# A change to a kernel

A Trainium2 kernel in raw Bass. Each change is traced through the code before it is run; then its result is given, and at the end why.

## The inputs

From the reference program:

~~~python
kernel_name = 'mk_metaformer_d1_conv_nchw256_r2_66d7ad'
_drawn_inputs = setup_inputs
def setup_inputs(seed: int=0):
    np.random.seed(seed)
    _w = jnp.asarray
    def _rec_inputs():
        import jax
        import jax.numpy as jnp
        _gk = jax.random.key(seed)
        x = -0.000125 + 0.9999 * jax.random.normal(jax.random.fold_in(_gk, 1), (32, 128, 32, 32), jnp.float32)
        return x
    x = _rec_inputs()
    def _L0_conv_setup():
        import jax, jax.numpy as jnp
        from jax import lax
        import numpy as np
        K = 3
        PAD = 1
        STRIDE = 1
        key = jax.random.key(seed)
        ks = jax.random.split(key, 6)
        b, c, h, w = (32, 128, 32, 32)
        dim = 128
        x = jax.random.normal(ks[0], (b, c, h, w), dtype=jnp.float32)
        w1 = jax.random.normal(ks[1], (dim * K * K, dim), dtype=jnp.float32) * 0.02
        b1 = jax.random.normal(ks[2], (dim * K * K,), dtype=jnp.float32) * 0.02
        w2 = jax.random.normal(ks[3], (dim * K * K, dim), dtype=jnp.float32) * 0.02
        b2 = jax.random.normal(ks[4], (dim * K * K,), dtype=jnp.float32) * 0.02
        bias = jnp.zeros((dim,), dtype=jnp.float32)
        return {'x': x, 'w1': w1, 'b1': b1, 'w2': w2, 'b2': b2, 'bias': bias}
    _L0_conv_all = _L0_conv_setup()
    _L0_conv_in = {k: v for k, v in _L0_conv_all.items() if k in ('w1', 'b1', 'w2', 'b2', 'bias')}
    del _L0_conv_all
    def _L0_ffn_setup():
        import jax, jax.numpy as jnp
        import numpy as np
        TOP_K = 2
        key = jax.random.key(seed)
        ks = jax.random.split(key, 4)
        B, L, D, H, E = (8, 2048, 128, 512, 8)
        s = 0.02
        return {'x': jax.random.normal(ks[0], (B, L, D), jnp.float32), 'Wg': jax.random.normal(ks[1], (D, E), jnp.float32) * s, 'bg': jnp.zeros((E,), jnp.float32), 'W1': jax.random.normal(ks[2], (E, D, H), jnp.float32) * s, 'b1': jnp.zeros((E, H), jnp.float32), 'W2': jax.random.normal(ks[3], (E, H, D), jnp.float32) * s, 'b2': jnp.zeros((E, D), jnp.float32)}
    _L0_ffn_all = _L0_ffn_setup()
    _L0_ffn_in = {k: v for k, v in _L0_ffn_all.items() if k in ('Wg', 'bg', 'W1', 'b1', 'W2', 'b2')}
    del _L0_ffn_all
    return {'x': x, 'L0_conv_w1': _L0_conv_in['w1'], 'L0_conv_b1': _L0_conv_in['b1'], 'L0_conv_w2': _L0_conv_in['w2'], 'L0_conv_b2': _L0_conv_in['b2'], 'L0_conv_bias': _L0_conv_in['bias'], 'L0_ffn_Wg': _L0_ffn_in['Wg'], 'L0_ffn_bg': _L0_ffn_in['bg'], 'L0_ffn_W1': _L0_ffn_in['W1'], 'L0_ffn_b1': _L0_ffn_in['b1'], 'L0_ffn_W2': _L0_ffn_in['W2'], 'L0_ffn_b2': _L0_ffn_in['b2']}
def setup_inputs(seed=0):
    import zlib
    import numpy as np
    out = dict(_drawn_inputs(seed))
    spreads = {'L0_conv_bias': (0.0, 0.33),
     'L0_ffn_bg': (0.0, 0.741),
     'L0_ffn_b1': (0.0, 0.8),
     'L0_ffn_b2': (0.0, 0.467)}
    factors = {'L0_ffn_Wg': 3.31, 'L0_ffn_W1': 6.1, 'L0_ffn_W2': 5.562}
    for name, (base, spread) in spreads.items():
        noise = np.random.default_rng([zlib.crc32(name.encode()), seed]).standard_normal(out[name].shape)
        drawn = base * np.exp(spread * noise) if base else spread * noise
        out[name] = jnp.asarray(drawn.astype(out[name].dtype))
    for name, factor in factors.items():
        out[name] = (out[name] * factor).astype(out[name].dtype)
    return out
~~~

## The kernel

This version passes the check below. Parts that the changes do not touch are left out, as marked.

~~~python
from contextlib import ExitStack
import concourse.bass as bass
from concourse import mybir
ALU = mybir.AluOpType
ACT = mybir.ActivationFunctionType
AX_X = mybir.AxisListType.X
F32 = mybir.dt.float32
F16 = mybir.dt.float16
BF16 = mybir.dt.bfloat16
I32 = mybir.dt.int32
U32 = mybir.dt.uint32
P = 128
# ... lines 13 to 19 left out
class Chain:
    def __init__(self, eng, sem, per_round):
        self.eng, self.sem, self.per_round, self.base, self.n = eng, sem, per_round, 0, 0
    def begin(self, n):
        self.base, self.n = n * self.per_round, 0
    def begin_at(self, base):
        self.base, self.n = base, 0
    def mark(self, ins):
        self.n += 1
        ins.then_inc(self.sem, 1)
    def wait(self):
        self.eng.wait_ge(self.sem, self.base + self.n)
    def link(self, ins):
        self.mark(ins)
        self.wait()
    def end(self):
        assert self.n == self.per_round, (self.n, self.per_round)
def conv_moe_block(nc, x, conv_w1, conv_b1, conv_w2, conv_b2, conv_bias, Wg, bg, W1, b1, W2, b2, out):
    NIMG, C, HH, WW = x.shape
    PIX = HH * WW
    NBLK = PIX // P
    NTOK = NIMG * PIX
    E, D, H = W1.shape
# ... lines 43 to 46 left out
    NU, NB2 = NIMG // 2, 2 * NBLK
# ... lines 48 to 53 left out
    DVE_TAPS = [k for k in range(TAPS) if k not in PE_TAPS]
    taps_pe = (PE_TAPS + (MORE,), PE_TAPS)
    taps_dve = ([k for k in DVE_TAPS if k != MORE], DVE_TAPS)
    NPAIR = E * (E - 1) // 2
# ... lines 58 to 61 left out
    NREG = max(NUP, NPAIR - NUP)
    T = 2 * P
    TB = T // P
    CAP = NTOK + 2 * T
    OFF = [a * (2 * E - a - 1) // 2 for a in range(E - 1)]
    NT = (NTOK + NPAIR * (T - 1)) // T
    NT_COLS = -(-NT // P)
    KS = 32
    QF = (NIMG // 2) * KS
# ... lines 71 to 74 left out
    assert NT + QF < JUMP
    assert 4 * NBLK == KS and KS >= NPAIR and PIX == 4 * QTR
    RW = D + 5
    W_LO, W_HI, ID, NMR, RSTD = range(D, D + 5)
    O_1H, O_1L, O_2, O_B2 = 0, H, 2 * H, 4 * H
    EW = 4 * H + D
    RING = 12
# ... lines 82 to 87 stand in the diff
    x_v = x.rearrange("n c h w -> n c (h w)")
    out_v = out.rearrange("n c h w -> n c (h w)")
    row = lambda v, n: v.rearrange("(a n) -> a n", a=1)
    with ExitStack() as ctx:
        def sb(name, shape, dt=F32, held=ctx):
            return held.enter_context(nc.sbuf_tensor(name, shape, dt))
        def psum(name, cols):
            return ctx.enter_context(nc.psum_tensor(name, [P, cols], F32))
        def sem(name):
            return ctx.enter_context(nc.semaphore(name))
# ... lines 98 to 100 left out
        ident = sb("ident", [P, P])
# ... lines 102 to 107 left out
        pair_base = sb("pair_base", [P, NPAIR])
        tile_no = sb("tile_no", [P, NT_COLS])
        pad_rows = sb("pad_rows", [P, TB, RW])
# ... lines 111 to 130 left out
        psA = psum("psA", 1024)
# ... lines 132 to 135 left out
        R_CNT, R_TAP = NB2 * NPAIR, (NB2 + 1) * NPAIR
        assert R_TAP + 4 * TAPS <= 512 and NB2 * G <= 512
        psVar, psConv = psV[:, 0:HALF], psV[:, HALF:2 * HALF]
        s_load = sem("weights_loaded")
        s_stage = sem("stage_loaded")
        s_const = sem("constants_made")
        s_ones, s_centre = sem("ones_made"), sem("centre_w_made")
        s_high2 = sem("w2_high")
        s_b2, s_b1 = sem("b2_loaded"), sem("b1_negated")
        s_high, s_low = sem("weights_high"), sem("weights_low")
        s_shift = sem("w1_centred")
        s_setup_pe = sem("setup_products")
        s_setup_act, s_setup_low = sem("setup_act"), sem("setup_low")
        pool16_ready = sem("pool16_ready")
        s_setup_dve = sem("setup_dve")
        x_in = [sem(f"x_in{j}") for j in range(4)]
        xc_ready, sq_ready, var_ready, ln_ready, sd_ready = map(sem, ("xc_ready", "sq_ready", "var_ready", "ln_ready", "sd_ready"))
        l_ready, sum_ready = sem("l_ready"), sem("sum_ready")
        tap_ready, z_ready, ez_ready, taps_ready, diag_ready, conv_ready = map(
            sem, ("tap_ready", "z_ready", "ez_ready", "taps_ready", "diag_ready", "conv_ready"))
        cv_ready, x_used, x1_ready = map(sem, ("cv_ready", "x_used", "x1_ready"))
        tok_ready, stat_ready, ssq_ready, tln_ready, rstd_ready, kept = map(
            sem, ("tok_ready", "stat_ready", "ssq_ready", "tln_ready", "rstd_ready", "kept"))
        lg_ready, gap_ready, e2_ready, pairs_ready, rank_ready, idx_ready = map(
            sem, ("lg_ready", "gap_ready", "e2_ready", "pairs_ready", "rank_ready", "idx_ready"))
# ... lines 161 to 167 stand in the diff
        xT_ready, xh_done, xl_done, h_ready, g_done, hi_dve, hi_act, lo_done, y_ready, ya_done, yt_done = map(
            sem, ("xT_ready", "xh_done", "xl_done", "h_ready", "g_done", "hi_dve", "hi_act", "lo_done", "y_ready",
                  "ya_done", "yt_done"))
        ye_in = [sem(f"ye_in{j}") for j in range(4)]
        yT_ready, o_ready = sem("yT_ready"), sem("o_ready")
        o_out = [sem(f"o_out{j}") for j in range(4)]
        yq_in = [sem(f"yq_in{c}") for c in range(4)]
        oq_out = [sem(f"oq_out{c}") for c in range(4)]
        oq_done = sem("oq_done")
# ... lines 177 to 183 left out
        rstd, nmr = ([sb(f"{n}{p}", [P, NB2]) for p in range(2)] for n in ("rstd", "nmr"))
        lg, lg2, eq, sc, m1h, m2h, mh = (sb(n, [P, NB2, E]) for n in ("lg", "lg2", "eq", "sc", "m1h", "m2h", "mh"))
        m1, m2, s1, s2, gap, den, wa, flag, idf = (sb(n, [P, NB2]) for n in ("m1", "m2", "s1", "s2", "gap", "den", "wa", "flag", "idf"))
        gaps, e2 = (sb(n, [P, NB2, 2]) for n in ("gaps", "e2"))
        pairs = sb("pairs", [P, NB2, NPAIR], BF16)
        by2, by4, by8, by16 = (sb(f"pairs_by{n}", [P, NB2 // n, NPAIR], BF16) for n in (2, 4, 8, 16))
        pos = sb("pos", [P, NB2, NPAIR])
        hist = sb("hist", [P, (NU + 1) * NPAIR])
        idx = [sb(f"idx{p}", [P, NB2], I32) for p in range(3)]
        zero28 = sb("zero28", [P, NPAIR])
        cw_flat = cw[:, :, :].rearrange("p a k -> p (a k)")
        up_to, new, tend, jump = (cw_flat[:, a:a + n] for a, n in ((0, QF + KS), (QF + KS, QF), (2 * QF + KS, QF), (3 * QF + KS, QF)))
        base_i = sb("base_i", [P, NPAIR], I32)
        tp, tst, trow, ta, tb_, tt1, down_, tq, over = (sb(n, [P, NT_COLS]) for n in ("tp", "tst", "trow", "ta", "tb", "tt1", "grows_down", "queue_at", "over"))
        tq_i = sb("tq_i", [P, NT_COLS], I32)
# ... lines 199 to 205 stand in the diff
        sq = sb("sq", [P, PIX], held=phase_a)
        lnv = sb("lnv", [P, PIX], held=phase_a)
        sd = sb("sd", [P, PIX], held=phase_a)
        seen, spare = lnv[:, 0:NU * NPAIR], lnv[:, QF:QF + NU * NPAIR].bitcast(I32)
        sel = lnv[:, QF:2 * QF]
        lp = [sb(f"lp{j}", [P, PH, PW], held=phase_a) for j in range(4)]
        x1 = [sb(f"x1_{j}", [P, PIX], held=phase_a) for j in range(4)]
        diag = [sb(f"diag{k}", [P, len(taps_pe[k]), P], held=phase_a) for k in range(2)]
        cv = [sb(f"cv{k}", [P, PIX], held=phase_a) for k in range(2)]
        rows = [sb(f"rows{p}", [P, NB2, RW], held=phase_a) for p in range(3)]
        turn_w = sb("turn_w", [P, P + G], held=phase_a)
# ... lines 217 to 222 stand in the diff
        xh = [sb(f"xh{q}", [P, T], F16) for q in range(4)]
        xl = [sb(f"xl{q}", [P, T], F16) for q in range(4)]
        g = [sb(f"g{side}", [P, HS * T]) for side in range(2)]
        gh = [[sb(f"gh{side}{q}", [P, HS * T], F16) for q in range(2)] for side in range(2)]
        gl = [[sb(f"gl{side}{q}", [P, HS * T], F16) for q in range(2)] for side in range(2)]
        ya = [sb(f"ya{q}", [P, TB, 2 * D]) for q in range(4)]
        yt = [sb(f"yt{r}", [P, TB, D]) for r in range(RING)]
        yq = [sb(f"yq{c}", [P, 2, D]) for c in range(4)]
        oq = [sb(f"oq{c}", [P, QTR]) for c in range(4)]
        ye = [sb(f"ye{j}", [P, NBLK, D]) for j in range(4)]
# ... lines 233 to 236 left out
        spread = lambda t: t[:, :].unsqueeze(2).broadcast_to([P, NB2, E])
        per_blk = lambda t, n: t[:, :].unsqueeze(1).broadcast_to([P, NB2, n])
        FIRST, LAST = 6, NU - 2
        class Step:
# ... lines 241 to 243 left out
            def on(self, stage):
                return not self.fixed or 0 <= 2 * self.t + self.r - (stage - 1) < NU
# ... lines 246 to 257 left out
        LAST_STEPS = [Step(s // 2, s % 2) for s in range(NU, NU + 3)]
# ... lines 259 to 275 left out
        def pad(eng, k):
# ... lines 277 to 283 left out
            eng.dma_start(rows_dram[bass.ds(first, T), :].rearrange("(p b) f -> p b f", b=TB), pad_rows[:, :, :]).then_inc(padded, 16)
        block = ctx.enter_context(nc.Block())
        @block.sync
        def _(sp):
            for free in oq_out:
                sp.sem_inc(free, 16)
            sp.sem_inc(oq_done, 2)
            def load(n, q):
                sp.dma_start(xb[q][:, :], x_v[n] if isinstance(n, int) else x_v[bass.ds(n, 1)].rearrange("a c m -> (a c) m")).then_inc(x_in[q], 16)
# ... lines 293 to 301 left out
            ):
                sp.dma_start(dst, src).then_inc(s_load, 16)
            for j in range(1, 4):
                load(j, j)
            sp.dma_start(stage_2, W2.rearrange("e (s p) d -> p e s d", p=P)).then_inc(s_stage, 16)
            sp.wait_ge(s_const, 1)
            b2_flat = b2.rearrange("(a e) d -> a (e d)", a=1)
            sp.dma_start(b2st[0:1, :], b2_flat).then_inc(s_b2, 16)
            sp.dma_start(b2st[32:33, :], b2_flat).then_inc(s_b2, 16)
            sp.wait_ge(s_low, 1)
            sp.dma_start(stage_1, W1.rearrange("e d h -> d e h")).then_inc(s_stage, 16)
            with sp.Fori(0, NIMG // 4 - 1, 1) as t:
                for j in range(4):
                    sp.wait_ge(x_used, 4 * t + j + 1)
                    load(4 * t + j + 4, j)
            sp.wait_ge(tab_ready, 1)
            for k in range(NPAIR // 2 + 1):
                pad(sp, k)
# ... lines 320 to 328 stand in the diff
                sp.dma_start(yq[c][:, :, :], y_img[bass.ds(n, 1), :, 2 * c:2 * c + 2, :].rearrange("a p b d -> (a p) b d")).then_inc(yq_in[c], 16)
            def store_quarter(c, n):
                sp.dma_start(out_v[bass.ds(n, 1), :, c * QTR:(c + 1) * QTR].rearrange("a c m -> (a c) m"), oq[c][:, :]).then_inc(oq_out[c], 16)
            def load_image(n):
                j = n % 4
                sp.dma_start(ye[j][:, :, :], y_img[n]).then_inc(ye_in[j], 16)
            def turnover(j, r, t):
                if not isinstance(j, int) or j < NT:
                    first = sp.value_load(tab[0:1, j:j + 1] if isinstance(j, int) else tab[0:1, bass.ds(j, 1)], min_val=0, max_val=NREG * CAP)
                sp.wait_ge(y_out[r], 16 * TB * t)
# ... lines 339 to 342 left out
                if not isinstance(j, int) or 0 <= j - lag < NQ:
                    sp.wait_ge(oq_done, j - lag + 3)
                    store_quarter(c, n)
                c, n = (r - Q_SP) % 4, 3 * t + (r - Q_SP) // 4
                if not isinstance(j, int) or 0 <= j - Q_SP < NQ:
                    if not isinstance(j, int) or j - Q_SP >= 4:
                        sp.wait_ge(xT_ready, j - Q_SP + Q_PE)
                    load_quarter(c, n)
# ... lines 351 to 361 stand in the diff
                    sp.wait_ge(y_out[r], 16 * TB * t)
                    load_rows(first, r)
            for j in range(Q_SP, Q_SP + RING):
                turnover(j, j % RING, j // RING)
            with sp.Fori(Q_SP // RING + 1, ROUNDS, 1) as t:
                for r in range(RING):
                    turnover(RING * t + r, r, t)
            for j in range(RING * ROUNDS, NT + RING):
                turnover(j, j % RING, j // RING)
                if j - RING == NT - 1 - NB2 // TB:
# ... lines 372 to 375 left out
            for j in range(4):
                sp.wait_ge(o_out[j], 16)
                sp.wait_ge(oq_out[j], 16 + 16 * (NQ // 4))
        @block.gpsimd
        def _(pool):
            gp = nc.gpsimd
            gp.memset(ones[:, :], 1.0)
            gp.memset(mean_w[:, :], 1.0 / C)
            gp.memset(eps_c[:, :], LN_C_EPS).then_inc(s_ones, 1)
            pool.wait_ge(s_ones, 1)
            gp.affine_select(out=ident[:, :], in_=ones[:, :], compare_op=ALU.is_equal, fill=0.0, base=0,
                             pattern=[[-1, P]], channel_multiplier=1).then_inc(s_ones, 1)
            gp.memset(b2st[:, :], 0.0).then_inc(s_const, 1)
            for j in range(4):
                gp.memset(lp[j][:, :, :], 0.0)
            gp.memset(ones_b[:, :], 1.0)
# ... lines 392 to 397 stand in the diff
            for p, pair in enumerate((0, 1, NU - 1)):
                gp.iota(rows[p][:, :, ID].rearrange("p (k b) -> p k b", k=2).bitcast(I32), [[PIX, 2], [1, NBLK]], base=(2 * pair - 4) * PIX,
                        channel_multiplier=NBLK)
            gp.memset(pad_rows[:, :, :], 0.0)
            gp.iota(desc[:, :], [[-1, E]], base=E, channel_multiplier=0, allow_small_or_imprecise_dtypes=True)
            gp.iota(tile_no[:, :], [[P, NT_COLS]], base=0, channel_multiplier=1, allow_small_or_imprecise_dtypes=True)
            gp.iota(pair_base[:, :], [[1, NPAIR]], base=0, channel_multiplier=0,
                    allow_small_or_imprecise_dtypes=True).then_inc(s_const, 1)
            pool.wait_ge(s_const, 2)
            gp.iota(pad_rows[:, :, ID].bitcast(I32), [[0, TB]], base=NTOK, channel_multiplier=1)
            gp.affine_select(out=tri[:, :], in_=ones[:, :], compare_op=ALU.is_gt, fill=0.0, base=0,
                             pattern=[[1, P]], channel_multiplier=-1).then_inc(s_const, 1)
# ... lines 410 to 414 left out
            def scatter(p):
# ... lines 416 to 420 left out
                for b in range(NB2):
                    gp.indirect_dma_start(rows_dram, bass.IndirectOffsetOnAxis(ap=idx[p][:, b:b + 1].bitcast(U32), axis=0),
                                          rows[p][:, b, :], None).then_inc(rows_out[2 * p + b // NBLK if p < 2 else 4], 16)
            with pool.Fori(0, NU // 2 - 1, 1) as t:
# ... lines 425 to 428 left out
            def normalise(j, r, t):
                q = r % 4
                pool.wait_ge(row_in[r % RING], 16 * (t + r // RING + 1))
                if not isinstance(j, int) or j >= 4:
                    pool.wait_ge(xT_ready, j - 3)
                pool.sem_inc(row_seen, 1)
                for b in range(TB):
                    last = gp.tensor_scalar(xn[q][:, b, :], rt[r % RING][:, b, 0:D], rt[r % RING][:, b, RSTD:RSTD + 1],
                                            rt[r % RING][:, b, NMR:NMR + 1], ALU.mult, ALU.add)
                last.then_inc(xn_done, 1)
            def finish(j, r):
                pool.wait_ge(ya_done, 2 * j + 2)
                gp.tensor_tensor(yt[r][:, :, :], ya[r % 4][:, :, 0:D], ya[r % 4][:, :, D:2 * D], ALU.add).then_inc(yt_done, 1)
                pool.reg_alu(tiles, tiles, 1, ALU.add)
                pool.wait_ge(s_const, 3)
                pool.wait_ge(yt_done, tiles)
# ... lines 445 to 451 stand in the diff
                finish(j, j)
            with pool.Fori(1, ROUNDS - 1, 1) as t:
                for r in range(RING):
                    normalise(RING * t + r + AHEAD, r + AHEAD, t)
                    finish(RING * t + r, r)
            for j in range(RING * (ROUNDS - 1), NT):
                if j + AHEAD < NT:
                    normalise(j + AHEAD, (j + AHEAD) % RING, (j + AHEAD) // RING)
                finish(j, j % RING)
        @block.scalar
        def _(act):
            sc_ = nc.scalar
            act.wait_ge(s_ones, 1)
            sc_.add_instruction(mybir.InstLoadActFuncSet(name=nc.get_next_instruction_name(), act_func_set_id=EXP_LN_TABLES, ins=[], outs=[]))
            def high_taps(n):
                act.wait_ge(s_setup_pe, n + 1)
                sc_.activation(cwT[:, n // 3, 3 * (n % 3):3 * (n % 3) + 3, 0, :], psT[:, (n % 2) * HALF:(n % 2) * HALF + 3 * P].rearrange("p (k c) -> p k c", c=P),
                               ACT.Copy, scale=(2 * (n // 3) - 1) * WSCALE).then_inc(s_setup_act, 1)
            def gate_bias():
                act.wait_ge(s_setup_pe, 7)
                sc_.activation(bgb[:, :], psG[:, 64:64 + E], ACT.Copy).then_inc(s_setup_act, 1)
            def high_w2(first, end):
                if first == 0:
                    act.wait_ge(s_stage, 16)
                for e in range(first, end):
                    sc_.activation(w2_e[:, e, :, 0, :], stage_2[:, e, :, :], ACT.Copy, scale=WSCALE).then_inc(s_high2, 1)
            def high_b2():
                act.wait_ge(s_b2, 32)
                sc_.activation(b2_e, b2st[:, :].rearrange("p (e d) -> p e d", e=E), ACT.Copy, scale=WSCALE).then_inc(s_high, 2)
            def square(st_, k):
# ... lines 482 to 484 left out
                sc_.activation(sq[:, :], psA[:, :], ACT.Square).then_inc(sq_ready, 1)
            def inv_std(st_, k, h):
# ... lines 487 to 489 left out
                sc_.activation(lnv[:, cols], psVar, ACT.Ln, bias=eps_c[:, :]).then_inc(ln_ready, 1)
# ... lines 491 to 493 left out
                sc_.activation(sd[:, cols], lnv[:, cols], ACT.Exp, scale=-0.5).then_inc(sd_ready, 1)
            def sum_up(st_, k):
                act.wait_ge(l_ready, st_.count(1, 2, k + 1))
                sc_.activation(img(sq), inner(2 * st_.slot(1) + k), ACT.Copy, scale=1.0 / PIX, accum_out=pooled[st_.slot(1)][:, 0, k:k + 1]).then_inc(sum_ready, 1)
# ... lines 498 to 506 left out
            def take(st_, k, h):
# ... lines 508 to 510 left out
                sc_.activation(cv[k][:, h * HALF:(h + 1) * HALF], psConv, ACT.Identity, bias=conv_b[:, :], scale=1.0).then_inc(cv_ready, 1)
            def token_std(st_, k):
# ... lines 513 to 526 left out
                sc_.activation(tln[:, :], ssq[:, :], ACT.Ln, bias=eps_t[:, :], scale=1.0 / D).then_inc(tln_ready, 1)
                act.wait_ge(tln_ready, n)
                sc_.activation(rstd[st_.slot(3)][:, k * NBLK:(k + 1) * NBLK], tln[:, :], ACT.Exp, scale=-0.5).then_inc(rstd_ready, 1)
            def keep(st_, k):
                p = st_.row_slot(3)
                if not st_.fixed or (st_.turns(3) > 0 and not st_.last(3)):
                    act.wait_ge(rows_out[2 * p + k], 16 * NBLK * st_.turns(3))
# ... lines 534 to 538 left out
                sc_.activation(rows[p][:, blks, RSTD], rstd[st_.slot(3)][:, blks], ACT.Copy, scale=2.0).then_inc(kept, 1)
            def weights_of(st_):
                act.wait_ge(gap_ready, st_.count(4, 1, 1))
                sc_.activation(e2[:, :, :], gaps[:, :, :], ACT.Exp).then_inc(e2_ready, 1)
            def high_w1(first, end):
                for e in range(first, end):
                    act.wait_ge(s_shift, e + 1)
                    sc_.activation(wall_e[:, e, O_1H:O_1L], shift_bank[e], ACT.Copy, scale=WSCALE).then_inc(s_high, 1)
            def step(st_):
# ... lines 548 to 553 left out
                for k in range(2):
# ... lines 555 to 582 left out
                    if k == 1 and st_.on(1):
                        act.wait_ge(z_ready, st_.count(1, 1, 1))
                        sc_.activation(ez[:, :, :], zd[:, :, :], ACT.Exp).then_inc(ez_ready, 1)
# ... lines 586 to 597 left out
            s16, s17, s18 = LAST_STEPS
# ... lines 599 to 609 left out
            weights_of(s17)
            token_std(s17, 0)
            keep(s17, 0)
            high_w1(0, 4)
            token_std(s17, 1)
            keep(s17, 1)
            high_w1(4, 5)
            weights_of(s18)
            act.wait_ge(tab_ready, 1)
# ... lines 619 to 624 stand in the diff
                    act.wait_ge(h_ready, 4 * j - 12)
                sc_.activation(xh[r % 4][:, :], psA[:, 512 * (r % 2):512 * (r % 2) + T], ACT.Copy).then_inc(xh_done, 1)
            def out_quarter(j, r):
                c, m = r % 4, j - Q_PE
                act.wait_ge(xT_ready, j + 4)
                act.wait_ge(oq_out[c], 4 * j - 4 * c - 4 * Q_PE + 16)
                sc_.activation(oq[c][:, :], psA[:, 512 * ((r + 3) % 2) + T:512 * ((r + 3) % 2) + T + QTR], ACT.Copy).then_inc(oq_done, 1)
            def gelu(j, side, r):
                q = r % 2
                for n in range(2):
# ... lines 635 to 638 left out
                    sc_.activation(g[side][:, cols], hbank[side][:, cols], ACT.Gelu, scale=1.0 / WSCALE).then_inc(g_done, 1)
                for n in range(1 - side, 2):
# ... lines 641 to 644 left out
                    sc_.activation(gh[side][q][:, cols], g[side][:, cols], ACT.Copy).then_inc(hi_act, 1)
# ... lines 646 to 675 left out
        def _(pe):
            te = nc.tensor
# ... lines 678 to 686 left out
            def gate_products():
                te.matmul(psG[:, 64:64 + E], ones[0:1, :], bgrow[:, :], start=True, stop=True)
                te.matmul(psG[:, 128:128 + E], mean_w[:, :], wg[:, :], start=True, stop=True).then_inc(s_setup_pe, 1)
# ... lines 690 to 699 left out
            def variance(st_, k, h):
# ... lines 701 to 704 left out
                te.matmul(psVar, mean_w[:, :], sq[:, h * HALF:(h + 1) * HALF], start=True, stop=True).then_inc(var_ready, 1)
# ... lines 706 to 808 left out
            def centre_w1(first, end):
                for e in range(first, end):
                    te.matmul(shift_bank[e], centre_w[:, :], stage_1[:, e, :], start=True, stop=False)
                    te.matmul(shift_bank[e], ident[0:E, e:e + 1].broadcast_to([E, P]), b1n[:, :], start=False, stop=True).then_inc(s_shift, 1)
            run_steps(pe, step)
            s16, s17, s18 = LAST_STEPS
# ... lines 815 to 824 left out
            turn(s17, 0)
            ranks(s17)
# ... lines 827 to 831 left out
            turn(s17, 1)
            pe.wait_ge(kept, NIMG)
            centre_w1(4, 5)
            ranks(s18)
            centre_w1(5, 7)
            pe.wait_ge(rank_read, NU)
            centre_w1(7, E)
            pe.wait_ge(tab_ready, 2)
            pe.wait_ge(s_low, 4)
            n = NT_COLS * P
# ... lines 842 to 849 stand in the diff
                at = 2 * j
                pe.load(off[r % 4] + off[r % 4 + 1], tab_off[0:1, at:at + 4] if isinstance(j, int) else tab_off[0:1, bass.ds(at, 4)])
            def weights(r, side):
                return pe.snap(off[r % 4][side], min_val=0, max_val=(E - 1) * EW)
            def turn_rows(j, r):
                pe.wait_ge(xn_done, j + 1)
                if not isinstance(j, int) or j >= 2:
                    pe.wait_ge(xl_done, j - 1)
                    pe.wait_ge(xh_done, j - 1)
                for b in range(TB):
                    last = te.transpose(psA[:, 512 * (r % 2) + b * P:512 * (r % 2) + (b + 1) * P], xn[r % 4][:, b, :], ident[:, :])
                return last
            def turn_quarter(j, r):
                c, at = r % 4, 512 * ((r + 3) % 2) + T
# ... lines 864 to 867 left out
                for b in range(2):
                    last = te.transpose(psA[:, at + b * P:at + (b + 1) * P], yq[c][:, b, :], ident[:, :])
# ... lines 870 to 884 left out
            def down(j, side, r):
# ... lines 886 to 902 left out
                bias = wall[:, bass.ds(w + O_B2, D)]
# ... lines 904 to 948 left out
        def _(dve):
            v = nc.vector
            dve.wait_ge(s_ones, 2)
            v.tensor_tensor(centre_w[:, :], ident[:, :], mean_w[:, :], ALU.subtract).then_inc(s_centre, 1)
            def low_taps(n):
# ... lines 954 to 956 left out
                v.scalar_tensor_tensor(out=part[:, :, 1, :], in0=psT[:, (n % 2) * HALF:(n % 2) * HALF + 3 * P].rearrange("p (k c) -> p k c", c=P),
                                       scalar=(2 * (n // 3) - 1) * WSCALE, in1=part[:, :, 0, :], op0=ALU.mult, op1=ALU.subtract).then_inc(s_setup_low, 1)
            def setup():
# ... lines 960 to 964 left out
                v.tensor_scalar(pair_base[:, NUP:NPAIR], pair_base[:, NUP:NPAIR], float(CAP), float(CAP * (1 - NUP) - 1), ALU.mult, ALU.add).then_inc(s_setup_dve, 1)
                dve.wait_ge(s_setup_dve, 1)
                v.tensor_copy(hist[:, 0:NPAIR], pair_base[:, :])
            def gate_weights():
                dve.wait_ge(s_setup_act, 7)
                v.tensor_tensor(cbd[:, :], cb[:, 1, :], cb[:, 0, :], ALU.subtract)
                v.tensor_scalar(b1n[:, :], b1r[:, :], 1.0 / D, None, ALU.mult).then_inc(s_b1, 1)
# ... lines 972 to 980 left out
            def low_b2():
                dve.wait_ge(s_high, 2)
                v.scalar_tensor_tensor(out=b2low[:, :].rearrange("p (e d) -> p e d", e=E), in0=b2st[:, :].rearrange("p (e d) -> p e d", e=E), scalar=WSCALE, in1=b2_e, op0=ALU.mult, op1=ALU.subtract).then_inc(s_setup_dve, 1)
# ... lines 984 to 989 left out
            def norm(st_, k):
# ... lines 991 to 994 left out
                v.tensor_tensor_reduce(inner(j), img(psA), img(sd), 1.0, LEAST, ALU.mult, ALU.max, pooled[st_.slot(1)][:, 1, k:k + 1]).then_inc(l_ready, 1)
# ... lines 996 to 1022 left out
            def window(st_, stage, k, first, end):
                j, n = 2 * st_.slot(stage) + k, st_.count(stage, 2, k)
                if first == 0:
                    c_win.begin_at(st_.count(stage, len(taps_dve[0]) + len(taps_dve[1]) - 2, k * (len(taps_dve[0]) - 1)))
                    dve.wait_ge(x_used, n + 1)
                for m in range(first, end):
                    dy, dx = divmod(taps_dve[k][m], 3)
                    ins = v.scalar_tensor_tensor(out=img(x1[j]), in0=lp[j][:, dy:dy + HH, dx:dx + WW],
                                                 scalar=taps[st_.slot(stage)][:, taps_dve[k][m], k:k + 1],
                                                 in1=img(x1[j]), op0=ALU.mult, op1=ALU.add)
                    if m < len(taps_dve[k]) - 1:
                        c_win.link(ins)
                    else:
                        ins.then_inc(x1_ready, 1)
            def shifts(st_):
# ... lines 1038 to 1040 left out
                v.scalar_tensor_tensor(out=lg[:, :, :], in0=neg[p][:, :, 0:E], scalar=-1.0, in1=spread(rstd[p]), op0=ALU.mult, op1=ALU.mult).then_inc(lg_ready, 1)
# ... lines 1042 to 1074 left out
            def place(st_):
# ... lines 1076 to 1081 left out
                v.tensor_tensor(after, now, psR[:, R_CNT:R_CNT + NPAIR], ALU.add).then_inc(rank_read, 1)
            def own_places(st_):
                c4.mark(v.tensor_tensor(pos[:, :, :], pos[:, :, :], pairs[:, :, :], ALU.mult))
            def number(st_):
# ... lines 1086 to 1089 left out
                if not st_.fixed or (st_.turns(4) > 0 and not st_.last(4)):
                    for k in range(2):
                        dve.wait_ge(rows_out[2 * st_.slot(4) + k], 16 * NBLK * st_.turns(4))
                v.scalar_tensor_tensor(out=idx[st_.row_slot(4)][:, :], in0=idf[:, :], scalar=-1.0, in1=idf[:, :], op0=ALU.mult, op1=ALU.max).then_inc(idx_ready, 1)
            def weigh(st_):
# ... lines 1095 to 1102 left out
                v.tensor_scalar(r_[:, :, ID].bitcast(I32), r_[:, :, ID].bitcast(I32), 4 * PIX, None, ALU.add).then_inc(routed_ready, 1)
                c4.end()
            N_DVE = len(DVE_TAPS)
            def step(st_):
# ... lines 1107 to 1138 left out
                if st_.on(2):
                    window(st_, 2, 0, 3, N_DVE - 1)
# ... lines 1141 to 1149 left out
            def low_w1(first, end):
                for e in range(first, end):
                    dve.wait_ge(s_high, 2 + e + 1)
                    v.scalar_tensor_tensor(out=wall_e[:, e, O_1L:O_2], in0=shift_bank[e], scalar=WSCALE, in1=wall_e[:, e, O_1H:O_1L], op0=ALU.mult, op1=ALU.subtract).then_inc(s_low, 1)
            cb_ = Chain(dve, chb, 0)
            def tiles_up_to(first, end):
                link = cb_.link
                n = (end - first) * NPAIR
                some, some_i = seen[:, 0:n], spare[:, 0:n]
                if first == 0:
                    link(v.memset(up_to, 0.0))
                link(v.tensor_tensor(some.rearrange("p (s k) -> p s k", k=NPAIR), hist[:, (first + 1) * NPAIR:(end + 1) * NPAIR].rearrange("p (s k) -> p s k", k=NPAIR),
                                     pair_base[:, :].unsqueeze(1).broadcast_to([P, end - first, NPAIR]), ALU.subtract))
                link(v.scalar_tensor_tensor(out=some, in0=some, scalar=-1.0, in1=some, op0=ALU.mult, op1=ALU.max))
                link(v.tensor_scalar(some, some, float(T - 1), None, ALU.add))
# ... lines 1165 to 1180 stand in the diff
            second_choice(s16)
            window(s16, 3, 1, 0, N_DVE)
            place(s16)
            own_places(s16)
            number(s16)
            weigh(s16)
            add_image(s16, 0)
            window(s16, 2, 0, 0, N_DVE - 1)
            shifts(s16)
# ... lines 1190 to 1204 stand in the diff
            place(s18)
            own_places(s18)
            number(s18)
            weigh(s18)
# ... lines 1209 to 1214 stand in the diff
            link(v.tensor_tensor_scan(tend, new, zero28[:, 0:1].broadcast_to([P, QF]), 0.0, ALU.add, ALU.add))
            for c in range(NT_COLS):
                link(v.scalar_tensor_tensor(out=sel, in0=tend, scalar=tile_no[:, c:c + 1], in1=jump, op0=ALU.is_le, op1=ALU.mult))
                link(v.tensor_reduce(tst[:, c:c + 1], sel, AX_X, ALU.add))
            link(v.tensor_scalar(tq[:, :], tst[:, :], float(JUMP // 2), None, ALU.add))
            link(v.tensor_copy(tq_i[:, :], tq[:, :]))
            link(v.tensor_scalar(tq_i[:, :], tq_i[:, :], JUMP.bit_length() - 1, None, ALU.arith_shift_right))
            link(v.tensor_copy(tq[:, :], tq_i[:, :]))
            link(v.tensor_scalar(tq_i[:, :], tq_i[:, :], KS - 1, None, ALU.bitwise_and))
            link(v.scalar_tensor_tensor(out=tst[:, :], in0=tq[:, :], scalar=float(-JUMP), in1=tst[:, :], op0=ALU.mult, op1=ALU.add))
            link(v.tensor_copy(tp[:, :], tq_i[:, :]))
            link(v.tensor_scalar(over[:, :], tq[:, :], float(QF), float(NREG * CAP // T), ALU.is_ge, ALU.mult))
# ... lines 1227 to 1232 stand in the diff
            link(v.scalar_tensor_tensor(out=trow[:, :], in0=down_[:, :], scalar=float((CAP - T - NUP * CAP) // T), in1=trow[:, :], op0=ALU.mult, op1=ALU.add))
            link(v.tensor_tensor(trow[:, :], trow[:, :], over[:, :], ALU.max))
            link(v.tensor_scalar(trow[:, :], trow[:, :], float(NREG * CAP // T), None, ALU.min))
            starts = lambda t: t[:, :].unsqueeze(1).broadcast_to([P, NT_COLS, E - 2])
            link(v.tensor_tensor(past[:, :, :], tp[:, :].unsqueeze(2).broadcast_to([P, NT_COLS, E - 2]), starts(off_k), ALU.is_ge))
            link(v.tensor_reduce(ta[:, :], past[:, :, :], AX_X, ALU.add))
            link(v.tensor_tensor(past[:, :, :], past[:, :, :], starts(off_step), ALU.mult))
# ... lines 1240 to 1252 stand in the diff
                v.tensor_tensor(xl[r % 4][:, :], psA[:, 512 * (r % 2):512 * (r % 2) + T], xh[r % 4][:, :], ALU.subtract).then_inc(xl_done, 1)
            def split(j, side, r):
                q = r % 2
                if not isinstance(j, int) or j >= 2:
                    dve.wait_ge(y_ready, 2 * j + side - 3)
                for n in range(2):
                    cols = slice(n * HT, (n + 1) * HT)
# ... lines 1260 to 1266 left out
            def combine(j, side, r):
# ... lines 1268 to 1273 left out
                for b in range(TB):
                    bank = ybank[side][:, 2 * b * D:2 * (b + 1) * D]
# ... lines 1276 to 1328 left out
~~~

## The check

Each version is built for the chip and then run in the instruction-level simulator with its race detector on. The run must end, and the outputs must be finite and agree with the reference within bounds. A version can fail by a data race, a semaphore race, a deadlock, NaN or inf, wrong values, a read of memory that it has not written, or a refusal by the build. The simulator fills memory that was never written with NaN and refuses most reads of bytes that still belong to an earlier tile. The race detector takes semaphore waits and drains, with what follows from them, as order. Queue order serves between TensorE's matmuls and transposes, except in the row-tile case below; on another engine it does not order a compute instruction's write after an earlier compute instruction's read, whatever the distance. It also counts as data races, when nothing orders them, two engines on one PSUM bank and 32-partition quadrant, reads included; two matmuls from different row tiles of one tiling mode into one bank and quadrant; and two Pool instructions in which different Q7 cores both read or both write the same 16 partitions, the cores being counted from each operand's start partition. A wait on an engine's compute instruction covers its earlier compute instructions. Most reads of SBUF or PSUM bytes last written under another tensor's name are refused, padding included.

## Change 1, to the kernel above

~~~diff
--- before.py
+++ after.py
@@ -82,6 +82,7 @@
     ROUNDS = NT // RING
     BODY = 4
     AHEAD = 5
+    EARLY = 4
     assert RING % BODY == 0 and BODY % 4 == 0 and ROUNDS > 2
     rows_dram = nc.dram_tensor("rows_by_pair", [NREG * CAP + T, RW], F32).ap()
     y_dram = nc.dram_tensor("token_out", [NTOK, D], F32).ap()
@@ -161,7 +162,7 @@
         rank_read, routed_ready = sem("rank_read"), sem("routed_ready")
         rows_out = [sem(f"rows_out{j}") for j in range(5)]
         ch_tap, ch_win, ch4, chb = map(sem, ("dve_tap_logits", "dve_window", "dve_s4", "dve_b"))
-        tab_ready, tab_turned, tab_in, padded, need_ready = map(sem, ("tab_ready", "tab_turned", "tab_in", "padded", "need_ready"))
+        tab_ready, tab_turned, tab_in, padded, rows_known = map(sem, ("tab_ready", "tab_turned", "tab_in", "padded", "rows_known"))
         row_in = [sem(f"row_in{r}") for r in range(RING)]
         y_out = [sem(f"y_out{r}") for r in range(RING)]
         xn_done, row_seen = sem("xn_done"), sem("row_seen")
@@ -199,7 +200,7 @@
         past = sb("past", [P, NT_COLS, E - 2])
         off_k, off_step = sb("off_k", [P, E - 2]), sb("off_step", [P, E - 2])
         tab = sb("tab", [1, NT_COLS * P], I32)
-        need = sb("need", [1, 2], I32)
+        need = sb("need", [1, 1], I32)
         tab_off = sb("tab_off", [1, NT_COLS * P * 2], I32)
         phase_a = ExitStack()
         xb = [sb(f"xb{j}", [P, PIX], held=phase_a) for j in range(4)]
@@ -217,6 +218,7 @@
         wgc = turn_w[:, P:P + G]
         neg = [sb(f"neg{p}", [P, NB2, G], held=phase_a) for p in range(2)]
         fit, fits = sb("fit", [P, NPAIR], held=phase_a), sb("fits", [P, 1], held=phase_a)
+        list_no = sb("list_no", [P, NPAIR], held=phase_a)
         phase_a.close()
         rt = [sb(f"rt{r}", [P, TB, RW]) for r in range(RING)]
         xn = [sb(f"xn{q}", [P, TB, D]) for q in range(4)]
@@ -320,9 +322,8 @@
             sp.wait_ge(tab_in, 1)
             for j, turns in enumerate((NU // 2, NU // 2, NU // 2 - 1, NU // 2 - 1)):
                 sp.wait_ge(rows_out[j], 16 * NBLK * turns)
-            sp.wait_ge(need_ready, 1)
-            need_rows = sp.value_load(need[0:1, 0:1], min_val=16, max_val=16 * NB2)
-            need_pads = sp.value_load(need[0:1, 1:2], min_val=16, max_val=16 * (NPAIR + 1))
+            sp.wait_ge(rows_known, 1)
+            enough = sp.value_load(need[0:1, 0:1], min_val=1, max_val=2)
             def load_rows(first, r):
                 sp.dma_start(rt[r][:, :, :], rows_dram[bass.ds(first, T), :].rearrange("(p b) f -> p b f", b=TB)).then_inc(row_in[r], 16)
             def load_quarter(c, n):
@@ -351,11 +352,11 @@
             for r in range(RING):
                 first = sp.value_load(tab[0:1, r:r + 1], min_val=0, max_val=NREG * CAP)
                 if r == 0:
-                    sp.wait_ge(rows_out[4], need_rows)
-                    sp.wait_ge(padded, need_pads)
+                    sp.wait_ge(rows_known, enough)
+                if r == EARLY:
+                    sp.wait_ge(rows_out[4], 16 * NB2)
+                    sp.wait_ge(padded, 16 * (NPAIR + 1))
                 load_rows(first, r)
-            sp.wait_ge(rows_out[4], 16 * NB2)
-            sp.wait_ge(padded, 16 * (NPAIR + 1))
             with sp.Fori(1, Q_SP // RING, 1) as t:
                 for r in range(RING):
                     first = sp.value_load(tab[0:1, bass.ds(RING * t + r, 1)], min_val=0, max_val=NREG * CAP)
@@ -392,6 +393,7 @@
             gp.memset(eps_t[:, :], LN_T_EPS)
             gp.memset(bias_sel[:, :], 0.0)
             gp.memset(zero28[:, :], 0.0)
+            gp.iota(list_no[:, :], [[1, NPAIR]], base=0, channel_multiplier=0, allow_small_or_imprecise_dtypes=True)
             for s in range(1, E - 1):
                 gp.memset(off_k[:, s - 1:s], float(OFF[s]))
                 gp.memset(off_step[:, s - 1:s], float(1 - OFF[s] + OFF[s - 1]))
@@ -445,7 +447,13 @@
                 for b in range(TB):
                     gp.indirect_dma_start(y_dram, bass.IndirectOffsetOnAxis(ap=rt[r][:, b, ID:ID + 1].bitcast(U32), axis=0),
                                           yt[r][:, b, :], None, bounds_check=NTOK - 1, oob_is_err=False).then_inc(y_out[r], 16)
-            for j in range(AHEAD):
+            pool.wait_ge(rows_out[4], 16 * NB2)
+            pool.wait_ge(padded, 16 * (NPAIR + 1))
+            pool.wait_ge(rows_known, 1)
+            pool.sem_inc(rows_known, 1)
+            pool.wait_ge(xn_done, EARLY)
+            pool.sem_inc(row_seen, EARLY)
+            for j in range(EARLY, AHEAD):
                 normalise(j, j, 0)
             for j in range(RING):
                 normalise(j + AHEAD, j + AHEAD, 0)
@@ -619,6 +627,11 @@
             for k in range(NPAIR // 2 + 1, NPAIR + 1):
                 pad(act, k)
             high_w1(5, E)
+            for j in range(EARLY):
+                act.wait_ge(row_in[j], 16)
+                for b in range(TB):
+                    last = sc_.activation(xn[j][:, b, :], rt[j][:, b, 0:D], ACT.Identity, bias=rt[j][:, b, NMR:NMR + 1], scale=rt[j][:, b, RSTD:RSTD + 1])
+                last.then_inc(xn_done, 1)
             def high(j, r):
                 act.wait_ge(xT_ready, j + 1)
                 if not isinstance(j, int) or j >= 4:
@@ -842,8 +855,10 @@
             for at, col in ((psA[0:1, 0:n], trow), (psA[0:1, HALF:HALF + n], ta), (psA[0:1, HALF + n:HALF + 2 * n], tb_)):
                 for c in range(NT_COLS):
                     last = te.matmul(at[:, c * P:(c + 1) * P], col[:, c:c + 1], ident[:, :], start=True, stop=True)
+            last = te.matmul(psA[0:1, n:n + P], fits[:, :], ident[:, :], start=True, stop=True)
             last.then_inc(tab_turned, 1)
             pe.wait_ge(tab_in, 1)
+            pe.wait_ge(rows_known, 1)
             pe.wait_ge(s_low, 2 + E)
             off = [[pe.alloc_register(f"off{q}{side}") for side in range(2)] for q in range(4)]
             def experts(j, r):
@@ -1165,16 +1180,18 @@
                 link(v.tensor_copy(some_i, some))
                 link(v.tensor_scalar(some_i, some_i, T.bit_length() - 1, None, ALU.arith_shift_right))
                 link(v.tensor_copy(up_to[:, KS * (first + 1):KS * (end + 1)].rearrange("p (s k) -> p s k", k=KS)[:, :, 0:NPAIR], some_i.rearrange("p (s k) -> p s k", k=NPAIR)))
-            def first_tiles():
+            def whole_tiles():
                 link = cb_.link
-                begun, whole = seen[:, 0:NPAIR], seen[:, (NU - 2) * NPAIR:(NU - 1) * NPAIR]
-                link(v.tensor_scalar(fit[:, :], whole, float(2 * T - 1), None, ALU.is_ge))
-                link(v.scalar_tensor_tensor(out=fit[:, :], in0=begun, scalar=float(T), in1=fit[:, :], op0=ALU.is_ge, op1=ALU.mult))
-                link(v.scalar_tensor_tensor(out=fit[:, :], in0=begun, scalar=float(2 * T - 1), in1=fit[:, :], op0=ALU.is_le, op1=ALU.mult))
+                whole = seen[:, (NU - 2) * NPAIR:(NU - 1) * NPAIR]
+                link(v.scalar_tensor_tensor(out=fit[:, :], in0=list_no[:, :], scalar=tp[:, 0:1], in1=whole, op0=ALU.is_equal, op1=ALU.mult))
                 link(v.tensor_reduce(fits[:, :], fit[:, :], AX_X, ALU.add))
-                link(v.tensor_scalar(fits[:, :], fits[:, :], float(NPAIR), None, ALU.is_ge))
-                v.tensor_scalar(need[:, 0:1], fits[0:1, :], float(16 - 16 * NB2), float(16 * NB2), ALU.mult, ALU.add)
-                v.tensor_scalar(need[:, 1:2], fits[0:1, :], float(-16 * NPAIR), float(16 * (NPAIR + 1)), ALU.mult, ALU.add).then_inc(need_ready, 1)
+                link(v.tensor_scalar(fit[:, 0:1], tt1[:, 0:1], float(T), float(2 * T - 1), ALU.mult, ALU.add))
+                link(v.tensor_tensor(fits[:, :], fits[:, :], fit[:, 0:1], ALU.is_ge))
+            def needs():
+                link = cb_.link
+                link(v.tensor_reduce(fit[0:1, 0:1], psA[0:1, NT_COLS * P:NT_COLS * P + EARLY], AX_X, ALU.add))
+                link(v.tensor_scalar(fit[0:1, 1:2], fit[0:1, 0:1], float(EARLY), None, ALU.is_ge))
+                v.tensor_scalar(need[:, 0:1], fit[0:1, 1:2], -1.0, 2.0, ALU.mult, ALU.add).then_inc(rows_known, 1)
             run_steps(dve, step)
             s16, s17, s18 = LAST_STEPS
             first_choice(s16)
@@ -1190,15 +1207,12 @@
             first_choice(s17)
             second_choice(s17)
             add_image(s16, 1)
-            window(s17, 3, 1, 0, 1)
+            window(s17, 3, 1, 0, N_DVE)
             place(s17)
             own_places(s17)
             number(s17)
             weigh(s17)
-            window(s17, 3, 1, 1, N_DVE)
             tiles_up_to(0, NU - 1)
-            first_tiles()
-            low_w1(0, 4)
             shifts(s17)
             first_choice(s18)
             second_choice(s18)
@@ -1209,6 +1223,7 @@
             link = cb_.link
             dve.wait_ge(idx_ready, NU)
             v.tensor_copy(base_i[:, :], hist[:, NU * NPAIR:(NU + 1) * NPAIR]).then_inc(tab_ready, 1)
+            low_w1(0, 2)
             tiles_up_to(NU - 1, NU)
             link(v.tensor_tensor(new, up_to[:, KS:KS + QF], up_to[:, 0:QF], ALU.subtract))
             link(v.scalar_tensor_tensor(out=jump, in0=up_to[:, 1:1 + QF], scalar=float(JUMP), in1=up_to[:, KS:KS + QF], op0=ALU.add, op1=ALU.subtract))
@@ -1227,6 +1242,7 @@
             link(v.tensor_scalar(trow[:, :], tp[:, :], float(CAP // T), None, ALU.mult))
             link(v.tensor_tensor(tt1[:, :], tile_no[:, :], tst[:, :], ALU.add))
             link(v.tensor_tensor(trow[:, :], trow[:, :], tt1[:, :], ALU.add))
+            whole_tiles()
             link(v.tensor_scalar(down_[:, :], tp[:, :], float(NUP), None, ALU.is_ge))
             link(v.tensor_tensor(tt1[:, :], tt1[:, :], down_[:, :], ALU.mult))
             link(v.scalar_tensor_tensor(out=trow[:, :], in0=tt1[:, :], scalar=-2.0, in1=trow[:, :], op0=ALU.mult, op1=ALU.add))
@@ -1240,13 +1256,14 @@
             link(v.tensor_reduce(tb_[:, :], past[:, :, :], AX_X, ALU.add))
             link(v.tensor_tensor(tb_[:, :], tb_[:, :], tp[:, :], ALU.add))
             v.tensor_scalar(tb_[:, :], tb_[:, :], 1.0, float(E - 1), ALU.add, ALU.min).then_inc(tab_ready, 1)
-            low_w1(4, 5)
+            low_w1(2, 5)
             dve.wait_ge(tab_turned, 1)
             n = NT_COLS * P
             v.tensor_scalar(tab[:, :], psA[0:1, 0:n], float(T), None, ALU.mult)
             for side in range(2):
                 last = v.tensor_scalar(tab_off[:, :].rearrange("a (n s) -> a n s", s=2)[:, :, side], psA[0:1, HALF + side * n:HALF + (side + 1) * n], float(EW), None, ALU.mult)
             last.then_inc(tab_in, 1)
+            needs()
             low_w1(5, E)
             def low(j, r):
                 dve.wait_ge(xh_done, j + 1)
~~~

### Trace

1. The diff in order, without judgement.
- `EARLY = 4`.
- `need_ready` becomes `rows_known`; `need` shrinks to [1, 1].
- `list_no`, [P, NPAIR] F32, joins the end of phase_a (112 bytes per partition).
- SP loads `enough` (1 or 2). Row loads 0 to 3 wait on `rows_known` only; the `rows_out[4]` and `padded` waits move to r == 4.
- Pool makes `list_no` by iota, and later waits, increments `rows_known`, waits `xn_done` ≥ 4, adds 4 to `row_seen`, and normalises from tile 4.
- ACT normalises tiles 0 to 3 into `xn[0..3]`.
- PE adds a matmul of `fits` into psA[0:1, n:n+P] and a wait on `rows_known`.
- DVE replaces `first_tiles` by `whole_tiles` and `needs`, joins a window, and splits `low_w1` as (0,2), (2,5), (5,E).

2. Sizes. NTOK = 32·1024 = 32768, T = 256, NPAIR = 28, so NT = (32768 + 28·255)//256 = 155, NT_COLS = 2 and n = 256. NU = 16, QF = 512. The table uses psA[0:1, 0:256], 512:768 and 768:1024. The new product takes columns 256:384, in the first bank and disjoint from the rest. Its `start=True` clears bits of that bank, but each product there is a single start-and-stop group; the Trainium skill's page on PSUM says the clear touches bits and not data. `trow` values survive.

3. Does `whole_tiles` read intact data? `seen` is lnv[:, 0:448]; `tiles_up_to(0, 15)` fills columns 0:420, and block 14 (392:420) holds |hist[15] − base| + 255, the list length after 15 units. `tiles_up_to(15, 16)` rewrites only columns 0:28 of `seen` and 512:540 of lnv through `spare`. `sel` takes 512:1024. Columns 392:420 stay intact.

4. Is the test right? `tp[:, 0:1]` on partition p is the list of tile p, and `tt1` there is `tile_no + tst`, the tile's number k in its list, read before `tt1` is multiplied by `down_`. The condition is count + 255 ≥ 256k + 511, that is count ≥ 256(k+1): the tile is filled by the first 15 units. For downward lists the absolute difference was taken, and `trow` reverses the row. SP already waits `rows_out[0..3]` for 8, 8, 7 and 7 turns, 15 units. Unit 15 and the pads write beyond that count, so an early read at `enough` = 1 overlaps neither. If any tile fails, the sum is below 4, `fit[0:1,1:2]` is 0 and `need` is 2. Both values lie within the load's bounds.

5. Chain and writers: each `whole_tiles` result is linked before its reader, and `fit[:, 0:1]` is overwritten only after the linked reduction. `fits` is complete before the second `tab_ready`, for which PE waits. `list_no` is written before the iota of `pair_base` that carries the second `s_const` increment; DVE's wait before its read of `pair_base` is in left-out lines, but any wait for that instruction covers `list_no` too.

6. Does `needs` race on psA? It reads after `tab_turned`, which now rides on the last matmul. PE's next psA writes are in `turn_rows`, after the new `pe.wait_ge(rows_known, 1)`, and that increment is on the last instruction of `needs`. The reduction has one PSUM input and an SBUF fp32 output: legal. `fit` is phase_a memory, but row loads start after `rows_known`. This closes.

7. `low_w1` order. PE waits `s_low` ≥ 4 before the table, and 2+E = 10 for all eight, so 4 means e = 0 and 1. DVE does (0,2) before the table arithmetic, so the wait is met: no cycle. Does PE overwrite shift banks 2 or 3 before the late reads in `low_w1(2,5)`? The assignment of `shift_bank` is left out. The printed wait for two entries before writing the two psA banks agrees with one bank an entry, and the printed PE work in between goes to `turn`, `ranks` and centring of other entries. ACT needs `s_shift` 5 for e = 4; PE gives it before `tab_ready`. No cycle appears.

8. `rows_known`. DVE raises it to 1; Pool waits ≥ 1 before its own increment to 2. Could the Pool increment meet a ≥ 1 wait first? No, it follows DVE's. A wait for 2 needs both, in that order. Pool reaches it after `rows_out[4]` = 256 and `padded` = 16·29, both issued by SP, ACT and Pool before their blocking waits here. With `enough` = 2, SP waits for Pool, Pool does not yet wait for SP's rows: no deadlock.

9. `xn_done`. ACT posts 1 to 4. Pool waits for 4 before its fifth. PE's waits j+1 thus each have one meeting increment. Pool's first write into `xn[0]`, at j = 4, waits `xT_ready` ≥ 1, after PE has read tile 0. `row_seen` gets 4 after ACT has read all four, so total counts match the old five. Second loads of rt[0..3] also wait `y_out`, far downstream.

10. Is ACT's instruction the same function? Identity with bias column NMR and scale column RSTD gives row·RSTD + NMR, as Pool's multiply and add. Both are [P,1] fp32 SBUF pointers; both b are written, so `xn` is whole. The ACT waits on `row_in[j]` ≥ 16 precede the reads.

11. Aliasing, the main risk: tiles 0 to 3 may now run through ACT, PE and DVE while unit 15's scatter still reads `rows[2]`. Sizes added up from the phase_a base, without alignment padding: rt 12·1064 = 12768, xn to 16864, xh and xl to 20960, g to 29152, gh and gl to 45536, ya to 53728 (HS = 4). In phase_a, xb, sq, lnv and sd take 28672, lp about 18.5 KiB (PH = PW = 34), x1 16384, then diag, cv 8192 and two `rows` of 8512. So `rows[2]` starts beyond 88 KB. `yt`, `yq` and later buffers also follow Pool's full wait or later work. No overlap.

12. Are old readers of xb[3] and sq, under xn, ordered before ACT's write? PE waits `kept` = NIMG, then signals DVE, then SP through `tab_in` and `rows_known`, and the load gives `row_in`. ACT's, PE's and DVE's phase_a work is behind that chain.

13. The joined window starts where its first part started, with the same `x_used` wait and `begin_at`; finishing earlier takes no new dependence. `tiles_up_to(0, NU - 1)` begins with a linked memset, which covers earlier DVE writes to `hist`.

14. Weighing: no fault follows from the printed lines. The riskiest access is the early row read beside unit 15's scatter; `fits` against `fit[:, 0:1]` with `ALU.is_ge`, and the fallback to `enough` = 2, close it. What remains is the left-out bank assignment in step 7. The forecast is a pass.

Verdict before the run: it passes the check (chance of passing: 80 in 100).

### Result

The version passed the check. It also gave the right result on a Trainium2 chip.

## Why change 1 passed

A near version failed with a semaphore race:

~~~text
SemaphoreRace: SP (I-371) waits for semaphore $154 rows_out4 >= 16, which can be met by Pool (I-1913) (incremented it to 16) and also by Pool (I-1958) (incremented it to 256): on hardware the wait may pass after either.
~~~

From that version to this one (the hunks that bear on the fault; 7 others are left out):

~~~diff
--- before.py
+++ after.py
@@ -323,7 +323,6 @@
             for j, turns in enumerate((NU // 2, NU // 2, NU // 2 - 1, NU // 2 - 1)):
                 sp.wait_ge(rows_out[j], 16 * NBLK * turns)
-            sp.wait_ge(need_ready, 1)
-            need_rows = sp.value_load(need[0:1, 0:1], min_val=16, max_val=16 * NB2)
-            need_pads = sp.value_load(need[0:1, 1:2], min_val=16, max_val=16 * (NPAIR + 1))
+            sp.wait_ge(rows_known, 1)
+            enough = sp.value_load(need[0:1, 0:1], min_val=1, max_val=2)
             def load_rows(first, r):
                 sp.dma_start(rt[r][:, :, :], rows_dram[bass.ds(first, T), :].rearrange("(p b) f -> p b f", b=TB)).then_inc(row_in[r], 16)
@@ -354,6 +353,5 @@
                 first = sp.value_load(tab[0:1, r:r + 1], min_val=0, max_val=NREG * CAP)
                 if r == 0:
-                    sp.wait_ge(rows_out[4], need_rows)
-                    sp.wait_ge(padded, need_pads)
+                    sp.wait_ge(rows_known, enough)
                 if r == EARLY:
                     sp.wait_ge(rows_out[4], 16 * NB2)
@@ -450,5 +448,11 @@
                     gp.indirect_dma_start(y_dram, bass.IndirectOffsetOnAxis(ap=rt[r][:, b, ID:ID + 1].bitcast(U32), axis=0),
                                           yt[r][:, b, :], None, bounds_check=NTOK - 1, oob_is_err=False).then_inc(y_out[r], 16)
-            for j in range(AHEAD):
+            pool.wait_ge(rows_out[4], 16 * NB2)
+            pool.wait_ge(padded, 16 * (NPAIR + 1))
+            pool.wait_ge(rows_known, 1)
+            pool.sem_inc(rows_known, 1)
+            pool.wait_ge(xn_done, EARLY)
+            pool.sem_inc(row_seen, EARLY)
+            for j in range(EARLY, AHEAD):
                 normalise(j, j, 0)
             for j in range(RING):
@@ -1183,6 +1192,5 @@
                 link(v.tensor_reduce(fit[0:1, 0:1], psA[0:1, NT_COLS * P:NT_COLS * P + EARLY], AX_X, ALU.add))
                 link(v.tensor_scalar(fit[0:1, 1:2], fit[0:1, 0:1], float(EARLY), None, ALU.is_ge))
-                v.tensor_scalar(need[:, 0:1], fit[0:1, 1:2], float(16 - 16 * NB2), float(16 * NB2), ALU.mult, ALU.add)
-                v.tensor_scalar(need[:, 1:2], fit[0:1, 1:2], float(-16 * NPAIR), float(16 * (NPAIR + 1)), ALU.mult, ALU.add).then_inc(need_ready, 1)
+                v.tensor_scalar(need[:, 0:1], fit[0:1, 1:2], -1.0, 2.0, ALU.mult, ALU.add).then_inc(rows_known, 1)
             run_steps(dve, step)
             s16, s17, s18 = LAST_STEPS
~~~

The early row load breaks most easily at its data-dependent wait. The version keeps this sound with `sp.wait_ge(rows_known, enough)`. The value 1 is met by the DVE increment that ends `needs`. The value 2 needs Pool's increment as well, and Pool raises it only after `pool.wait_ge(rows_out[4], 16 * NB2)`, the `padded` wait and `pool.wait_ge(rows_known, 1)`. The two increments are thus ordered, so neither wait can be met by an alternative increment.

The near version waited on `rows_out[4]` itself with `need_rows`. Loaded as 16, that wait stops at the first of sixteen scatter increments, and the message names Pool raising the semaphore to 16 and to 256 as both able to meet it. The rule comes from the message. The DMA page agrees in kind: with several DMAs sharing one semaphore, an intermediate value does not tell whose data has landed.

The same wait stood in the kernel before the change. There `first_tiles` gave 16 only if all 28 lists fitted. Likely the check's inputs gave 256, the full count; the loaded value is not printed.

The data side holds too: the test is count ≥ 256(k+1) after 15 units, whose scatters SP has already waited for.

The trace in hindsight. The forecast was right. Step 8 decided it: DVE's increment first, Pool's second, so "A wait for 2 needs both, in that order". Step 4 closed the data side with recounted numbers (8 + 7 = 15 units; count ≥ 256(k+1)).

Step 11 has a slip: with its own PH and PW, `lp` takes 4 × 34 × 34 × 4 = 18,496 bytes, about 18.1 KiB and not 18.5 KiB; its conclusion does not depend on this.

Step 7 rested on the left-out `shift_bank` assignment and on unprinted earlier `s_low` increments. Step 11 took PH and PW as 34, and HS as 4, from left-out lines. The pass settles those doubts for the simulator, and the chip's right result supports them. The trace did not remark that the removed `need_rows` wait was itself fragile.

To carry over. When a wait value is loaded at run time, check for each possible value that every increment it does not count is ordered after the wait or after the increments it counts; a partial count on a semaphore shared by several DMAs in flight together does not give that order, so raise a separate semaphore behind the full wait.
